# A change to a kernel

A Trainium2 kernel in raw Bass. Each change is traced through the code before it is run; then its result is given, and at the end why.

## The kernel

This version passes the check below. Parts that the changes do not touch are left out, as marked.

~~~python
import numpy as np
from contextlib import ExitStack
import concourse.bass as bass
from concourse import mybir
def build_block(nc, t, out):
    fp32 = mybir.dt.float32
    fp32r = mybir.dt.float32r
    ALU = mybir.AluOpType
    ACT = mybir.ActivationFunctionType
    AX = mybir.AxisListType
    B, L, D = t["x"].shape
    P = 128
    H, HD = 16, 32
    MLP = t["W1"].shape[1]
    KD = D // P
    KM = MLP // P
    CH = 512
    NCH = L // CH
    TT = CH // P
    NG = H * HD // P
    GH = P // HD
    KT = L // P
# ... lines 23 to 25 left out
    NC = B * NCH
    RAW = 3 * D // 2
# ... lines 28 to 30 left out
    PARTS = 3 * HD
    ROWS = PARTS + 2
    NU = B * NG * NCH
# ... lines 34 to 47 stand in the diff
    NPC = KM // HB
    TR, SIDE, MM = (0, 1), 2, (3, 4, 5, 6, 7)
    SMAX, ST, PV_BANK, DEN_BANK = (0, 1, 2), (3, 4, 5), 6, 7
    ACC, TR2, UP = (0, 1, 2, 3), (4, 5), (6, 7)
    whole = ExitStack()
    with whole:
        def sem(name):
            return whole.enter_context(nc.semaphore(name))
        def sems(name, n):
            return [sem(f"{name}{i}") for i in range(n)]
# ... lines 58 to 83 left out
        ident = keep("ident", [P, P])
        ones = keep("ones", [P, HD])
        cols = keep("cols", [P, 64])
# ... lines 87 to 96 stand in the diff
        qk_out = [s1(f"qk_out{i}", [P, 2, CH], fp32r) for i in range(3)]
        v_out = [s1(f"v_out{i}", [P, D]) for i in range(3)]
        bv = s1("bv", [P, D])
        stats = s1("stats", [P, TT, 6])
        moments = s1("moments", [P, TT, 2])
        inv_std = s1("inv_std", [P, TT])
        s0 = Region()
        wt = [s0(f"wt{i}", [P, KD, 3 * D]) for i in range(2)]
# ... lines 105 to 111 stand in the diff
        ln_tmp = [s0(f"ln_tmp{i}", [P, KD, B]) for i in range(2)]
        s0.close()
# ... lines 114 to 125 left out
        early = Region(top=True)
# ... lines 127 to 129 left out
        v_group = [early("v_group0", [P, KT, P])]
        q_stack[0] = early("q_stack0", [ROWS, GH, CH], fp32r)
        max_part = early("max_part", [P, N_MAX])
# ... lines 133 to 149 stand in the diff
        gated = [project_region(f"gated{i}", [P, D]) for i in range(2)]
        gates = [s2("gates_other", [P, D]), project_region("gates_last", [P, D])]
        den_turned = project_region("den_turned", [P, CH])
        den_inv = project_region("den_inv", [P, CH // HD])
        weighted = [project_region(f"weighted{i}", [P, CH]) for i in range(2)]
        last = Region(top=True)
# ... lines 156 to 189 left out
        psum = whole.enter_context(nc.psum_tensor("psum", [P, 8, 512], fp32))
        qk_dram = nc.dram_tensor("qk_parts", (B, 2, 2 * D, L), fp32, kind="Internal").ap()
        v_dram = nc.dram_tensor("v_rows", (B, L, D), fp32, kind="Internal").ap()
# ... lines 193 to 198 stand in the diff
        pe_feat, dve_full, act_feat, dve_lo = (sem("pe_feat"), sem("dve_full"), sem("act_feat"),
                                               sem("dve_lo"))
        pe_proj1, act_qk, dve_evict1 = sem("pe_proj1"), sem("act_qk"), sem("dve_evict1")
        pe_side, side_free, dve_side, dve_rows = (sem("pe_side"), sem("side_free"),
# ... lines 203 to 209 stand in the diff
        a_wproj = sem("a_wproj")
        pe_smax, dve_smax, dve_gather = sem("pe_smax"), sem("dve_smax"), sem("dve_gather")
        dve_neghi = sem("dve_neghi")
        pe_st, act_exp, pe_pv, act_weighted = (sem("pe_st"), sem("act_exp"), sem("pe_pv"),
                                               sem("act_weighted"))
        pool_sum, pe_den, dve_turned, dve_recip, dve_spread, dve_attn = (
            sem("pool_sum"), sem("pe_den"), sem("dve_turned"), sem("dve_recip"),
            sem("dve_spread"), sem("dve_attn"))
        act_ahi, pool_alo, pe_proj2, dve_gated = (sem("act_ahi"), sem("pool_alo"),
# ... lines 219 to 224 stand in the diff
        dve_norm2, act_sqrt2, dve_xn2 = sem("dve_norm2"), sem("act_sqrt2"), sem("dve_xn2")
        pe_tr2, dve_full2, act_h2, dve_lo2 = (sem("pe_tr2"), sem("dve_full2"), sem("act_h2"),
                                              sem("dve_lo2"))
        pe_up, act_g, act_ghi, dve_glo, pe_down = (sem("pe_up"), sem("act_g"), sem("act_ghi"),
                                                   sem("dve_glo"), sem("pe_down"))
        dve_y2, dve_x2, act_sq, dve_rms, act_rms = (sem("dve_y2"), sem("dve_x2"), sem("act_sq"),
                                                    sem("dve_rms"), sem("act_rms"))
        dve_out, pool_out, pool_bias = sem("dve_out"), sem("pool_out"), sem("pool_bias")
        pool_eps = sem("pool_eps")
        pe_end, dve_end_y, dve_end_x, act_end_sq, act_end_root = (
            sem("pe_end"), sem("dve_end_y"), sem("dve_end_x"), sem("act_end_sq"),
# ... lines 236 to 247 stand in the diff
            sp.dma_start(cond[:, :], t["cond"]).then_inc(a_cond, 16)
            sp.dma_start(x_bufs[0][:, :, :], x_chunk(0)).then_inc(a_x[0], 16)
            for name, at, n in (("bt", 0, 24), ("g1", 24, 4), ("be1", 28, 4), ("g2", 32, 4),
                                ("be2", 36, 4), ("bqkv", 40, 8), ("b1", 48, KM)):
# ... lines 252 to 258 stand in the diff
            for k in range(KD):
                sp.wait_ge(act_wsplit, k + 1)
                sp.wait_ge(pool_wsplit, k + 1)
# ... lines 262 to 269 left out
            for c in range(NC):
# ... lines 271 to 275 left out
                for j in range(2 * KD):
                    n = c * 2 * KD + j
                    sp.wait_ge(act_qk, n + 1)
                    sp.wait_ge(dve_evict1, c * 12 + j + 1)
                    sp.dma_start(
                        qk_dram[b, :, j * P:(j + 1) * P, half * CH:(half + 1) * CH]
                        .rearrange("s p t -> p s t"),
# ... lines 283 to 289 stand in the diff
                    sp.wait_ge(dve_evict1, c * 12 + 8 + i + 1)
                    sp.dma_start(v_dram[b, at:at + P, :],
                                 v_out[n % 3][:, :]).then_inc(a_v[n % 3], 16)
# ... lines 293 to 295 left out
        def sp_side(sp, k):
            if k in (2, 3):
                half = k - 2
                bt_at, bias = ((2 * D, "bproj"), (5 * D, "b2"))[half]
                if half:
                    sp.wait_ge(a_rows, 16)
                for n, src in enumerate((t["bt"][bt_at:bt_at + D], t[bias][0:D])):
                    sp.dma_start(row_bias[:, n, :],
                                 src.partition_broadcast(B)).then_inc(a_rowb, 16)
                sp.wait_ge(dve_rows, 2 * half + 2)
                sp.dma_start(rows_dram[2 * half:2 * half + 2, :, :].rearrange("n b d -> b n d"),
                             rows[:, :, :]).then_inc(a_rows, 16)
            elif k == 5:
                sp.wait_ge(side_free, 4)
                sp.wait_ge(act_wsplit, 2 * KD)
                sp.wait_ge(pool_wsplit, 2 * KD)
                sp.wait_ge(a_rows, 32)
                sp.dma_start(wp[:, :, :],
                             t["w_proj"].rearrange("(r p) c -> p r c", p=P)).then_inc(a_wp, 16)
                sp.dma_start(cq[:, :], t["cond"]).then_inc(a_cq, 16)
                for n, src in enumerate((t["b_proj"][0:D], t["b_proj"][D:2 * D],
                                         t["rms_weight"])):
                    sp.dma_start(out_bias[:, n, :],
                                 src.partition_broadcast(B)).then_inc(a_ob, 16)
            elif k == 40:
                sp.wait_ge(dve_rows, 7)
                sp.dma_start(rows_dram[4:6, :, :].rearrange("n b d -> b n d"),
                             emb[:, :, :]).then_inc(a_rows, 16)
        def sp_early_load(sp, j):
# ... lines 325 to 333 left out
            elif j == 3:
                for i in range(3):
# ... lines 336 to 342 stand in the diff
            at = D + g * P
# ... lines 344 to 368 left out
                             m[:, :].bitcast(fp32)).then_inc(a_m[u % 3], 16)
# ... lines 370 to 376 stand in the diff
                if between:
                    between()
                pe.matmul(dst, lh, rh, start=n == 0, stop=False)
                pe.matmul(dst, lh, rl, start=False, stop=False)
                last = pe.matmul(dst, ll, rh, start=False, stop=n == len(terms) - 1)
            return last
        def pe_setup_part(pe):
            pe.wait_ge(act_silu, 1)
            pe.wait_ge(pool_const, 2)
            for k in range(KD):
                i = pe.transpose(psum[:, MM[0], k * B:(k + 1) * B], silu[:, k * P:(k + 1) * P],
                                 ident[0:B, 0:B])
            i.then_inc(pe_setup, 1)
# ... lines 390 to 405 stand in the diff
            if f == 0:
                pe.wait_ge(dve_xn, c + 1)
            if n >= 2:
                pe.wait_ge(dve_full, n - 1)
            for i in range(TT):
# ... lines 411 to 425 stand in the diff
                pe.wait_ge(side_free, 4)
                pe.wait_ge(pool_const, 4)
                pe.wait_ge(dve_side, 9)
                pe.matmul(psum[:, SIDE, 0:1], ones_sq[:, :], small[:, 0:1], start=True,
                          stop=True).then_inc(pe_side, 1)
            elif k is not None and k >= 15 and k <= 36 and k % 3 == 0:
                r = k // 3 - 5
                pe.wait_ge(side_free, 5 + r)
                pe.wait_ge(dve_side, 12 + 5 * (r + 1))
                for kk in range(KD):
                    i = pe.transpose(psum[:, SIDE, kk * P:(kk + 1) * P],
                                     wp[:, r, kk * P:(kk + 1) * P], ident[:, :])
                i.then_inc(pe_side, 1)
            elif k == 39:
                pe.wait_ge(side_free, 13)
                pe.wait_ge(dve_side, 62)
                for kk in range(KD):
                    i = pe.transpose(psum[:, SIDE, kk * B:(kk + 1) * B],
                                     cq[:, kk * P:(kk + 1) * P], ident[0:B, 0:B])
                i.then_inc(pe_side, 1)
            elif k == 40:
                for n in range(2):
                    pe.wait_ge(side_free, 14 + n)
                    for kk in range(KD):
                        i = pe.matmul(psum[0:B, SIDE, :], cqT[:, kk, :],
                                      wpT[:, kk, n * D:(n + 1) * D], start=kk == 0,
                                      stop=kk == KD - 1)
                    i.then_inc(pe_side, 1)
# ... lines 454 to 473 left out
        def pe_send_max(pe, at, u):
            pe.wait_ge(dve_smax, at.turn - 2)
            pe.wait_ge(dve_gather, u + 1)
            pe.transpose(psum[0:GH * TT, SMAX[at.turn % 3], 0:P], max_q[:, :],
                         ident[:, :]).then_inc(pe_smax, 1)
# ... lines 479 to 510 stand in the diff
                                  lo[:, k, :]) for k in range(KD)]
                    else:
                        if last and j == 2 * KD:
                            pe_send_max(pe, at, 0)
# ... lines 515 to 540 stand in the diff
                    act.wait_ge(pe_proj1, c * 12 + j + 1)
                    if n == 0:
# ... lines 543 to 556 stand in the diff
                        act.activation(wpT[:, :, r * P:(r + 1) * P],
                                       psum[:, SIDE, :].rearrange("p (k d) -> p k d", k=KD),
                                       ACT.Copy).then_inc(side_free, 1)
# ... lines 560 to 570 stand in the diff
            if c >= 2 and f == 0:
                act.wait_ge(pe_proj1, (c - 1) * 12)
            act.activation(hT[c % 2][0][:, f, :], h_full[n % 2][:, :],
                           ACT.Copy).then_inc(act_feat, 1)
# ... lines 575 to 628 left out
        def dve_feature_lo(dve, c, f):
            n = c * KD + f
            if c >= 2 and f == 0:
                dve.wait_ge(pe_proj1, (c - 1) * 12)
            dve.wait_ge(act_feat, n + 1)
# ... lines 634 to 641 stand in the diff
                dve.wait_ge(pe_side, k + 1)
# ... lines 643 to 749 left out
        def dve_send_max(dve, at, u):
# ... lines 751 to 753 left out
            bank = SMAX[at.turn % 3]
# ... lines 755 to 757 left out
            dve.scalar_tensor_tensor(negmax_lo[:, :], psum[0:GH * TT, bank, 0:P], -1.0,
                                     negmax_hi[:, :].bitcast(fp32), ALU.mult,
# ... lines 760 to 767 stand in the diff
# ... lines 768 to 774 left out
            def early(count):
                for _ in range(count):
                    if at.n < N_MAX + LEAD:
                        dve_maximum(dve, at)
            for c in range(NC):
                last = c == NC - 1
# ... lines 781 to 798 stand in the diff
                    if j == 1 and not last:
                        dve_normalise(dve, c + 1)
                    if j >= KD and not last:
# ... lines 802 to 806 left out
                for i in range(TT):
                    n = c * TT + i
                    if last:
                        early(KD)
                    dve.wait_ge(pe_proj1, c * 12 + 8 + i + 1)
                    if n == 0:
# ... lines 813 to 819 stand in the diff
            pool.wait_ge(pool_const, 1)
# ... lines 821 to 826 stand in the diff
                    pool.wait_ge(act_wsplit, n * KD + k + 1)
                    cut = slice(n * RAW, (n + 1) * RAW)
                    pool.tensor_tensor(wqkv_lo[:, k, cut], wqkv_raw[k][:, :],
# ... lines 830 to 885 left out
        def pe_score(pe, u, kt, h):
            G = u // NCH
            n = (u * KT + kt) * GH + h
            if kt == 0 and h == 0:
                pe.wait_ge(a_m[u % 3], 32 * (u // 3 + 1))
# ... lines 891 to 896 stand in the diff
            G = u // NCH
            pe.wait_ge(act_exp, (u * KT + kt + 1) * GH)
            if kt == 0:
# ... lines 900 to 922 stand in the diff
# ... lines 923 to 928 left out
            left, right = ((hi, wproj_hi), (hi, wproj_lo), (lo, wproj_hi))[kind]
# ... lines 930 to 933 left out
        def pe_project(pe, n, bank):
# ... lines 935 to 941 stand in the diff
                    if what == "s":
                        pe_score(pe, u, *divmod(scores, GH))
# ... lines 944 to 962 left out
        def act_project(act, n):
# ... lines 964 to 970 left out
            act.activation(attn_hi[n % 2][:, :, :], attn[b % 2][:, :, i * P:(i + 1) * P],
                           ACT.Copy).then_inc(act_ahi, 1)
        def act_weigh(act, u):
            act.wait_ge(pe_pv, KT * (u + 1))
            if u >= 2:
# ... lines 976 to 1004 stand in the diff
                        act_weigh(act, u - 1)
# ... lines 1006 to 1012 stand in the diff
# ... lines 1013 to 1033 left out
        def dve_gate(dve, n, bank):
# ... lines 1035 to 1039 left out
                dve.wait_ge(a_gated[n % 2], 16 * (n // 2))
# ... lines 1041 to 1051 stand in the diff
                        dve_maximum(dve, at)
# ... lines 1053 to 1064 left out
        def pool_project(pool, n):
# ... lines 1066 to 1068 left out
                pool.wait_ge(pe_proj2, n - 1)
# ... lines 1070 to 1075 stand in the diff
            pool.wait_ge(dve_wprojlo, 1)
            for i in range(3):
                pool.wait_ge(a_qk[i], 16 * ((NC * 8 + 2 - i) // 3))
                pool.wait_ge(a_v[i], 16 * ((NC * 4 + 2 - i) // 3))
# ... lines 1080 to 1099 stand in the diff
        def tail_bank(n):
            return SMAX[(FIRST_TAIL + n - TAIL[0]) % 3]
# ... lines 1102 to 1118 left out
        def act_weights(act, m):
            view, _, hi, _ = weight_view(m)
            act.wait_ge(a_wr[m % 3], 16 * (m // 3 + 1))
            act.activation(hi[:, :, :], view, ACT.Copy).then_inc(act_w12, 1)
        def pool_weights(pool, m):
            view, _, hi, lo = weight_view(m)
# ... lines 1125 to 1156 left out
                load_weights(sp, m)
# ... lines 1158 to 1164 stand in the diff
# ... lines 1165 to 1172 left out
        def pe_tail(pe):
            at = TAIL[0]
            for kt in range(KT - PV_LAG, KT):
                pe_values(pe, NU - 1, kt)
# ... lines 1177 to 1185 stand in the diff
                pe_project(pe, tile, tail_bank(tile))
                if n in (6, 7):
                    pe_transpose_h(pe, 0, (2 * n - 12, 2 * n - 11))
        def act_tail(act):
            act_project(act, TAIL[0])
# ... lines 1191 to 1197 stand in the diff
            act_weights(act, 1)
# ... lines 1199 to 1209 left out
        def dve_tail(dve):
            at = TAIL[0]
            dve_gate(dve, at - 1, DEN_BANK)
            dve_gate(dve, at, tail_bank(at))
            dve_gate(dve, at + 1, tail_bank(at + 1))
            dve_turn(dve, NU - 1)
# ... lines 1216 to 1222 stand in the diff
                if n == 3:
# ... lines 1224 to 1229 left out
        def pool_residual_part(pool, c, k):
# ... lines 1231 to 1233 left out
            if what == 0:
                pool.wait_ge(a_x1[c % 2], 16 * (c // 2 + 1))
                pool.wait_ge(a_g1b, 16 * (c // NCH + 1))
                pool.tensor_tensor(o, o,
                                   gate1_bias[:, :].unsqueeze(1).to_broadcast([P, TT // 2, D]),
                                   ALU.add).then_inc(pool_x1, 1)
            else:
                pool.wait_ge(a_gr, 16 * (c + 1))
                pool.wait_ge(pool_x1, 4 * c + half + 1)
# ... lines 1243 to 1252 stand in the diff
            pool_project(pool, TAIL[6])
# ... lines 1254 to 1313 left out
        def pe_up_tile(pe, c, i):
            piece, at = divmod(i, HB)
            cut = slice(at * P, (at + 1) * P)
# ... lines 1317 to 1344 left out
        def pe_down_products(pe, n, m):
# ... lines 1346 to 1348 left out
            cut = slice(m * P, (m + 1) * P)
# ... lines 1350 to 1668 left out
~~~

## The check

Each version is built for the chip and then run in the instruction-level simulator with its race detector on. The run must end, and the outputs must be finite and agree with the reference within bounds. A version can fail by a data race, a semaphore race, a deadlock, NaN or inf, wrong values, a read of memory that it has not written, or a refusal by the build. The simulator fills memory that was never written with NaN and refuses most reads of bytes that still belong to an earlier tile. The race detector takes semaphore waits and drains, with what follows from them, as order. Queue order serves between TensorE's matmuls and transposes, except in the row-tile case below; on another engine it does not order a compute instruction's write after an earlier compute instruction's read, whatever the distance. It also counts as data races, when nothing orders them, two engines on one PSUM bank and 32-partition quadrant, reads included; two matmuls from different row tiles of one tiling mode into one bank and quadrant; and two Pool instructions in which different Q7 cores both read or both write the same 16 partitions, the cores being counted from each operand's start partition. A wait on an engine's compute instruction covers its earlier compute instructions. Most reads of SBUF or PSUM bytes last written under another tensor's name are refused, padding included.

## Change 1, to the kernel above

~~~diff
--- before.py
+++ after.py
@@ -34,14 +34,14 @@
     NGRP = B * NG
     PER_B = NG * NCH
     N_MAX = GH * TT * NCH
-    ORDER = ("sgmsmsmsmDsmsmmssmasVDmssmsmmswDVtmrmmspssmVVV!n"
-             "VssmjmjmjjsjmsmssmjmjsmsjmjssmsmjsjmsmmjsssmmVV")
+    ORDER = ("smsmsmgsmwVVsmmmasssmVsmsmsmsmsDssmsmsmsmsmVmsm"
+             "ssmmsmsVtDrpnVVV!mssjmjmjsmjmjssmsjmjsmsjmjjmjj")
     LAST = KT - 1
     SUMMED = KT - 2
-    AHEAD = 0
-    LEAD = N_MAX + AHEAD - ORDER.split("!")[0].count("m")
+    LEAD = N_MAX - ORDER.split("!")[0].count("m")
     PV_LAG = 2
-    RING = 6
+    ROUND_TILES = (0, 1, 4)
+    BEFORE = {0: 1, 1: 4, 4: 0}
     PROJ_LAG = PER_B + 1
     TAIL = list(range(NU - PROJ_LAG, B * KT))
     HB = 2
@@ -87,10 +87,10 @@
         ln_scale = keep("ln_scale", [P, 2, KD, B])
         ln_shift = keep("ln_shift", [P, 2, KD, B])
         s1 = Region()
+        x_bufs = [s1(f"x_in{i}", [P, TT, D]) for i in range(2)]
+        xn = s1("xn", [P, TT, D])
         wqkv_hi = s1("wqkv_hi", [P, KD, 3 * D], fp32r)
         wqkv_lo = s1("wqkv_lo", [P, KD, 3 * D], fp32r)
-        x_bufs = [s1(f"x_in{i}", [P, TT, D]) for i in range(2)]
-        xn = s1("xn", [P, TT, D])
         h_full = [s1(f"h_full{i}", [P, CH]) for i in range(2)]
         hT = [(s1(f"hT_hi{i}", [P, KD, CH], fp32r), s1(f"hT_lo{i}", [P, KD, CH], fp32r))
               for i in range(2)]
@@ -105,7 +105,9 @@
         wqkv_raw = [s0(f"wqkv_raw{i}", [P, RAW]) for i in range(KD)]
         cond = s0("cond", [B, D])
         silu = s0("silu", [B, D])
-        siluT = s0("siluT", [P, KD, B])
+        siluT = s0("siluT", [P, KD, HD])
+        ln_rows = s0("ln_rows", [P, 2, D])
+        fold = s0("fold", [P, B])
         vec_rows = s0("vec_rows", [64, P])
         row_bias = s0("row_bias", [B, 2, D])
         rows = s0("rows", [B, 2, D])
@@ -133,17 +135,18 @@
         max_q = early("max_q", [P, GH * TT])
         negmax_hi = early("negmax_hi", [GH * TT, P], fp32r)
         negmax_lo = early("negmax_lo", [GH * TT, P], fp32r)
-        prob_sum = [early("prob_sum0", [P, GH, CH])]
+        probs_round = [early("probs_round0", [P, GH, CH])]
         wproj_hi = wproj_region("wproj_hi", [P, KD, D], fp32r)
         wproj_lo = wproj_region("wproj_lo", [P, KD, D], fp32r)
         s1.close()
         s2 = Region()
         project_region = Region(top=True)
+        probs_round += [s2(f"probs_round{i}", [P, GH, CH]) for i in (1, 2)]
+        probs_own = {kt: s2(f"probs{kt}", [P, GH, CH]) for kt in range(KT)
+                     if kt not in ROUND_TILES}
         k_stack.append(s2("k_stack1", [ROWS, GH, L], fp32r))
         q_stack.append(s2("q_stack2", [ROWS, GH, CH], fp32r))
         v_group.append(s2("v_group1", [P, KT, P]))
-        prob_sum.append(s2("prob_sum1", [P, GH, CH]))
-        probs = [s2(f"probs{i}", [P, GH, CH]) for i in range(RING)]
         attn = [s2("attn_other", [P, NG, L]), project_region("attn_last", [P, NG, L])]
         attn_hi = [project_region(f"attn_hi{i}", [P, NG, P], fp32r) for i in range(2)]
         attn_lo = [project_region(f"attn_lo{i}", [P, NG, P], fp32r) for i in range(2)]
@@ -193,6 +196,8 @@
         gated_dram = nc.dram_tensor("gated_attention", (B, L, D), fp32, kind="Internal").ap()
         rows_dram = nc.dram_tensor("cond_rows", (6, B, D), fp32, kind="Internal").ap()
         pool_const, pool_wsplit, pool_ones = sem("pool_const"), sem("pool_wsplit"), sem("pool_ones")
+        pool_pad, dve_fold, pe_rows, act_rows = (sem("pool_pad"), sem("dve_fold"), sem("pe_rows"),
+                                                 sem("act_rows"))
         act_silu, pe_setup, dve_setup = sem("act_silu"), sem("pe_setup"), sem("dve_setup")
         act_wsplit, act_sqrt1 = sem("act_wsplit"), sem("act_sqrt1")
         dve_norm1, dve_xn, dve_ln = sem("dve_norm1"), sem("dve_xn"), sem("dve_ln")
@@ -203,7 +208,7 @@
                                                   sem("dve_side"), sem("dve_rows"))
         act_wprojhi, dve_wprojlo = sem("act_wprojhi"), sem("dve_wprojlo")
         a_cond, a_vec, a_bv, a_wtg = sem("a_cond"), sem("a_vec"), sem("a_bv"), sem("a_wt_gate")
-        a_wt, a_wraw, a_x = sems("a_wt", 2), sems("a_wraw", KD), sems("a_x", 2)
+        a_wt, a_wraw, a_x = sems("a_wt", 3), sems("a_wraw", KD), sems("a_x", 2)
         a_qk, a_v = sems("a_qk", 3), sems("a_v", 3)
         a_rowb, a_rows, a_wp, a_cq, a_ob = (sem("a_row_bias"), sem("a_rows"), sem("a_wp"),
                                             sem("a_cq"), sem("a_out_bias"))
@@ -219,6 +224,7 @@
                                                   sem("pe_proj2"), sem("dve_gated"))
         a_k, a_q, a_m, a_vg = sems("a_k", 2), sems("a_q", 3), sems("a_m", 3), sems("a_vg", 2)
         a_gated, a_g = sems("a_gated", 2), sems("a_g", 2)
+        a_merge = sems("a_merge", 2)
         a_wr, act_w12, pool_w12 = sems("a_wr", 3), sem("act_w12"), sem("pool_w12")
         a_x1, a_g1b, a_r3, a_y = sems("a_x1", 2), sem("a_gate1_bias"), sem("a_rows3"), sems("a_y", 2)
         a_gr, pool_x1 = sem("a_gated_read"), sem("pool_x1")
@@ -236,12 +242,22 @@
             sem("act_end_root"))
         dve_end_inv, dve_end_out, pool_end_out, a_end = (
             sem("dve_end_inv"), sem("dve_end_out"), sem("pool_end_out"), sems("a_end", TT))
+        def bank1(n):
+            return MM[(n + 3) % 5]
         def side_step(c, j):
             return None if j in (1, 2) else c * 6 + {0: 0}.get(j, j - 2)
+        def side_load(step):
+            return None if step is None else step - 8 if step < 19 else step - 14
+        def side_part(step):
+            if step is None or step < 10:
+                return None
+            return step - 8 if step < 13 else step - 14 if step >= 19 else None
         def piece_of(n):
             return (n + 1) * P > RAW
-        def slot(u, kt):
-            return (u * KT + kt) % RING
+        def probs(u, kt):
+            if kt in ROUND_TILES:
+                return probs_round[(u + ROUND_TILES.index(kt)) % 3]
+            return probs_own[kt]
         def sums_done(u, kt):
             return (SUMMED - 1) * u + max(kt, 1)
         def sp_stage1(sp):
@@ -252,7 +268,8 @@
                 sp.dma_start(vec_rows[at:at + n, :],
                              t[name][0:n * P].rearrange("(n p) -> n p", p=P)).then_inc(a_vec, 16)
             wt_view = t["Wt"].rearrange("(k p) n -> p k n", p=P)
-            sp.dma_start(wt[0][:, :, 0:2 * D], wt_view[:, :, 0:2 * D]).then_inc(a_wt[0], 16)
+            sp.dma_start(wt[0][:, :, 0:D], wt_view[:, :, 0:D]).then_inc(a_wt[0], 16)
+            sp.dma_start(wt[0][:, :, D:2 * D], wt_view[:, :, D:2 * D]).then_inc(a_wt[2], 16)
             for k in range(KD):
                 sp.dma_start(wqkv_raw[k][:, :],
                              t["Wqkv"][k * P:(k + 1) * P, 0:RAW]).then_inc(a_wraw[k], 16)
@@ -283,7 +300,7 @@
                         qk_out[n % 3][:, :, :].bitcast(fp32)).then_inc(a_qk[n % 3], 16)
                     if c == NC - 2:
                         sp_early_load(sp, j)
-                    sp_side(sp, side_step(c, j))
+                    sp_side(sp, side_load(side_step(c, j)))
                 for i in range(TT):
                     n = c * TT + i
                     at = half * CH + i * P
@@ -336,7 +353,7 @@
                     sp.wait_ge(a_v[i], 16 * ((2 * TT + 2 - i) // 3))
                 load_values(sp, 0)
             elif j == 4:
-                sp.dma_start(prob_sum[0][:, :, :],
+                sp.dma_start(probs_round[0][:, :, :],
                              t["Wproj"].rearrange("(k p) n -> p k n", p=P)).then_inc(a_wproj, 16)
         def load_keys(sp, G):
             b, g = divmod(G, NG)
@@ -370,7 +387,7 @@
         def ring_of_send(u):
             if u == 0:
                 return N_MAX
-            return min(N_MAX * (u + 1) + AHEAD, N_MAX * NU) + u
+            return N_MAX * (u + 1) + u
         def three_pass(pe, dst, terms, between=None):
             last = None
             for n, (lh, ll, rh, rl) in enumerate(terms):
@@ -390,16 +407,31 @@
             pe.wait_ge(a_vec, 7 * 16)
             pe.transpose(psum[:, MM[1], 0:64], vec_rows[:, :],
                          ident[0:64, 0:64]).then_inc(pe_setup, 1)
+        def pe_norm_rows(pe, half, n):
+            if half == 0:
+                pe.wait_ge(dve_setup, 1)
+                pe.wait_ge(a_wt[(0, 2)[n]], 16)
+                bank = MM[2 + n]
+            else:
+                pe.wait_ge(a_wt[1], 16)
+                if n:
+                    pe.wait_ge(act_rows, 3)
+                else:
+                    pe.wait_ge(side_free, 1)
+                bank = SIDE
+            for k in range(KD):
+                i = pe.matmul(psum[k * HD:(k + 1) * HD, bank, :], siluT[:, k, :],
+                              wt[half][:, k, n * D:(n + 1) * D], start=True, stop=True)
+            i.then_inc(pe_rows, 1)
         def pe_norm_vectors(pe, half):
-            pe.wait_ge(dve_setup, 1)
-            pe.wait_ge(a_wt[half], 16)
-            if half:
-                pe.wait_ge(side_free, 1)
-            for j in range(2 * KD):
-                for k in range(KD):
+            pe.wait_ge(dve_fold, 1)
+            for n in range(2):
+                pe.wait_ge(act_rows, 2 * half + (n + 1 if half == 0 else 2))
+                for f in range(KD):
+                    j = n * KD + f
                     i = pe.matmul(psum[:, SIDE, j * B:(j + 1) * B],
-                                  wt[half][:, k, j * P:(j + 1) * P], siluT[:, k, :],
-                                  start=k == 0, stop=k == KD - 1)
+                                  ln_rows[:, n, f * P:(f + 1) * P], fold[:, :], start=True,
+                                  stop=True)
             i.then_inc(pe_side, 1)
         def pe_features(pe, c, f):
             n = c * KD + f
@@ -411,15 +443,18 @@
                 tr = pe.transpose(psum[:, TR[n % 2], i * P:(i + 1) * P],
                                   xn[:, i, f * P:(f + 1) * P], ident[:, :])
             tr.then_inc(pe_feat, 1)
-        def pe_side_work(pe, k):
-            if k == 1:
+        def pe_side_work(pe, step):
+            k = side_part(step)
+            if step in (7, 8):
+                pe_norm_rows(pe, 1, step - 7)
+            elif step == 9:
                 pe_norm_vectors(pe, 1)
             elif k in (2, 3):
                 half = k - 2
                 pe.wait_ge(a_wtg, 16)
                 pe.wait_ge(side_free, k)
                 for kk in range(KD):
-                    i = pe.matmul(psum[0:B, SIDE, :], siluT[:, kk, :],
+                    i = pe.matmul(psum[0:B, SIDE, :], siluT[:, kk, 0:B],
                                   wt[half][:, kk, 2 * D:3 * D], start=kk == 0, stop=kk == KD - 1)
                 i.then_inc(pe_side, 1)
             elif k == 11:
@@ -479,32 +514,34 @@
             at.turn += 1
         def pe_stage1(pe, at):
             pe_setup_part(pe)
+            for n in range(2):
+                pe_norm_rows(pe, 0, n)
+            pe.wait_ge(pool_const, 2)
+            for f in range(2):
+                pe_features(pe, 0, f)
             pe_norm_vectors(pe, 0)
-            pe.wait_ge(pool_const, 2)
-            for f in range(KD):
+            for f in range(2, KD):
                 pe_features(pe, 0, f)
             def early():
                 if at.n < N_MAX + LEAD:
                     pe_maximum(pe, at)
+            pe_first_products(pe)
             for c in range(NC):
                 hi, lo = hT[c % 2]
                 last = c == NC - 1
-                if last:
-                    pe.wait_ge(dve_full, NC * KD)
-                    pe.wait_ge(side_free, 16)
                 for j in range(3 * KD):
                     n = c * 3 * KD + j
-                    if j == 0:
+                    if j == 0 and c:
                         pe.wait_ge(act_feat, (c + 1) * KD)
                         pe.wait_ge(dve_lo, (c + 1) * KD)
-                    if n < len(MM):
-                        if n < 2:
-                            pe.wait_ge(dve_setup, n + 1)
-                    else:
+                    if n >= len(MM):
                         pe.wait_ge(dve_evict1, n - len(MM) + 1)
-                    if c == 0 and j in (0, 6):
-                        pe.wait_ge(act_wsplit, KD if j == 0 else 2 * KD)
-                        pe.wait_ge(pool_wsplit, KD if j == 0 else 2 * KD)
+                    if c == 0 and j == 6:
+                        pe.wait_ge(act_wsplit, 2 * KD)
+                        pe.wait_ge(pool_wsplit, 2 * KD)
+                    if last and j == 1:
+                        pe.wait_ge(dve_full, NC * KD)
+                        pe.wait_ge(side_free, 16)
                     if j < 2 * KD:
                         cut = slice(j * P, (j + 1) * P)
                         terms = [(wqkv_hi[:, k, cut], wqkv_lo[:, k, cut], hi[:, k, :],
@@ -515,26 +552,50 @@
                         cut = slice((j - 2 * KD) * P, (j - 2 * KD + 1) * P)
                         terms = [(hi[:, k, cut], lo[:, k, cut], wqkv_hi[:, k, 2 * D:3 * D],
                                   wqkv_lo[:, k, 2 * D:3 * D]) for k in range(KD)]
-                    three_pass(pe, psum[:, MM[n % 5], :], terms,
-                               early if last else None).then_inc(pe_proj1, 1)
+                    if n >= len(MM):
+                        three_pass(pe, psum[:, bank1(n), :], terms,
+                                   early if last and j else None).then_inc(pe_proj1, 1)
                     if KD <= j < 2 * KD and not last:
                         pe_features(pe, c + 1, j - KD)
                     if j < 2 * KD:
                         pe_side_work(pe, side_step(c, j))
+        def pe_first_products(pe):
+            hi, lo = hT[0]
+            pe.wait_ge(dve_setup, 2)
+            pe.wait_ge(act_rows, 2)
+            for k in range(KD):
+                pe.wait_ge(act_feat, k + 1)
+                pe.wait_ge(dve_lo, k + 1)
+                pe.wait_ge(act_wsplit, k + 1)
+                pe.wait_ge(pool_wsplit, k + 1)
+                for j in range(len(MM)):
+                    cut = slice(j * P, (j + 1) * P)
+                    left, right, out = wqkv_hi[:, k, cut], hi[:, k, :], psum[:, bank1(j), :]
+                    pe.matmul(out, left, right, start=k == 0, stop=False)
+                    pe.matmul(out, left, lo[:, k, :], start=False, stop=False)
+                    i = pe.matmul(out, wqkv_lo[:, k, cut], right, start=False, stop=k == KD - 1)
+                    if k == KD - 1:
+                        i.then_inc(pe_proj1, 1)
         def act_stage1(act):
             act.wait_ge(a_cond, 16)
             act.activation(silu[:, :], cond[:, :], ACT.Silu).then_inc(act_silu, 1)
+            act_norm_rows(act, 0, 0)
             act_sqrt(act, 0)
-            act_split_wqkv(act, 0)
-            for f in range(KD):
+            act_norm_rows(act, 0, 1)
+            for k in range(KD - 1):
+                act_split_wqkv(act, 0, k)
+            act_feature(act, 0, 0)
+            act_split_wqkv(act, 0, KD - 1)
+            for f in range(1, KD):
                 act_feature(act, 0, f)
-            act_split_wqkv(act, 1)
+            for k in range(KD):
+                act_split_wqkv(act, 1, k)
             for c in range(NC):
                 last = c == NC - 1
                 if last:
                     act.wait_ge(a_wproj, 16)
                     act.wait_ge(side_free, 16)
-                    act.activation(wproj_hi[:, :, :], prob_sum[0][:, :, :],
+                    act.activation(wproj_hi[:, :, :], probs_round[0][:, :, :],
                                    ACT.Copy).then_inc(act_wprojhi, 1)
                 for j in range(2 * KD):
                     n = c * 2 * KD + j
@@ -543,14 +604,17 @@
                         act.wait_ge(dve_setup, 2)
                     if n >= 3:
                         act.wait_ge(a_qk[n % 3], 16 * (n // 3))
-                    act.activation(qk_out[n % 3][:, 0, :], psum[:, MM[(c * 12 + j) % 5], :],
+                    act.activation(qk_out[n % 3][:, 0, :], psum[:, bank1(c * 12 + j), :],
                                    ACT.Identity,
                                    bias=cols[:, BQK + j:BQK + j + 1]).then_inc(act_qk, 1)
                     if j == 1 and not last:
                         act_sqrt(act, c + 1)
                     if j >= KD and not last:
                         act_feature(act, c + 1, j - KD)
-                    k = side_step(c, j)
+                    step = side_step(c, j)
+                    k = side_part(step)
+                    if step in (7, 8):
+                        act_norm_rows(act, 1, step - 7)
                     if k is not None and 15 <= k <= 36 and k % 3 == 0:
                         r = k // 3 - 5
                         act.wait_ge(pe_side, 6 + r)
@@ -560,11 +624,16 @@
         def act_sqrt(act, c):
             act.wait_ge(dve_norm1, 4 * (c + 1))
             act.activation(inv_std[:, :], inv_std[:, :], ACT.Sqrt).then_inc(act_sqrt1, 1)
-        def act_split_wqkv(act, n):
-            for k in range(KD):
-                act.wait_ge(a_wraw[k], 16 * (n + 1))
-                act.activation(wqkv_hi[:, k, n * RAW:(n + 1) * RAW], wqkv_raw[k][:, :],
-                               ACT.Copy).then_inc(act_wsplit, 1)
+        def act_norm_rows(act, half, n):
+            act.wait_ge(pe_rows, 2 * half + n + 1)
+            if half:
+                act.wait_ge(pe_side, 1)
+            act.activation(ln_rows[:, n, :], psum[:, SIDE if half else MM[2 + n], :],
+                           ACT.Copy).then_inc(act_rows, 1)
+        def act_split_wqkv(act, n, k):
+            act.wait_ge(a_wraw[k], 16 * (n + 1))
+            act.activation(wqkv_hi[:, k, n * RAW:(n + 1) * RAW], wqkv_raw[k][:, :],
+                           ACT.Copy).then_inc(act_wsplit, 1)
         def act_feature(act, c, f):
             n = c * KD + f
             act.wait_ge(dve_full, n + 1)
@@ -634,8 +703,9 @@
             dve.tensor_tensor(hT[c % 2][1][:, f, :], h_full[n % 2][:, :],
                               hT[c % 2][0][:, f, :].bitcast(fp32),
                               ALU.subtract).then_inc(dve_lo, 1)
-        def dve_side_work(dve, k):
-            if k == 1:
+        def dve_side_work(dve, step):
+            k = side_part(step)
+            if step == 9:
                 dve_norm_vectors(dve, 1)
             elif k in (2, 3):
                 half = k - 2
@@ -760,8 +830,12 @@
                                      ALU.subtract).then_inc(dve_smax, 1)
             at.turn += 1
         def dve_stage1(dve, at):
+            dve.wait_ge(pool_const, 2)
+            dve.tensor_reduce(fold[:, :], ident[:, :].rearrange("p (k b) -> p b k", b=HD)[:, 0:B, :],
+                              axis=AX.X, op=ALU.add).then_inc(dve_fold, 1)
             dve.wait_ge(pe_setup, 1)
-            dve.tensor_copy(siluT[:, :, :], psum[:, MM[0], 0:KD * B]
+            dve.wait_ge(pool_pad, 1)
+            dve.tensor_copy(siluT[:, :, 0:B], psum[:, MM[0], 0:KD * B]
                             .rearrange("p (k b) -> p k b", k=KD)).then_inc(dve_setup, 1)
             dve.wait_ge(pe_setup, 2)
             dve.tensor_copy(cols[:, :], psum[:, MM[1], 0:64]).then_inc(dve_setup, 1)
@@ -781,18 +855,18 @@
                 if last:
                     dve.wait_ge(a_wproj, 16)
                     dve.wait_ge(act_wprojhi, 1)
-                    dve.tensor_tensor(wproj_lo[:, :, :], prob_sum[0][:, :, :],
+                    dve.tensor_tensor(wproj_lo[:, :, :], probs_round[0][:, :, :],
                                       wproj_hi[:, :, :].bitcast(fp32),
                                       ALU.subtract).then_inc(dve_wprojlo, 1)
                 for j in range(2 * KD):
                     n = c * 2 * KD + j
-                    if last:
+                    if last and j:
                         early(KD)
                     dve.wait_ge(act_qk, n + 1)
                     if n >= 3:
                         dve.wait_ge(a_qk[n % 3], 16 * (n // 3))
                     o = qk_out[n % 3]
-                    dve.scalar_tensor_tensor(o[:, 1, :], psum[:, MM[(c * 12 + j) % 5], :],
+                    dve.scalar_tensor_tensor(o[:, 1, :], psum[:, bank1(c * 12 + j), :],
                                              cols[:, BQK + j:BQK + j + 1],
                                              o[:, 0, :].bitcast(fp32), ALU.add,
                                              ALU.subtract).then_inc(dve_evict1, 1)
@@ -813,7 +887,7 @@
                         dve.wait_ge(a_bv, 16)
                     if n >= 3:
                         dve.wait_ge(a_v[n % 3], 16 * (n // 3))
-                    dve.tensor_tensor(v_out[n % 3][:, :], psum[:, MM[(c * 12 + 8 + i) % 5], :],
+                    dve.tensor_tensor(v_out[n % 3][:, :], psum[:, bank1(c * 12 + 8 + i), :],
                                       bv[:, :], ALU.add).then_inc(dve_evict1, 1)
         def pool_stage1(pool):
             pool.memset(ident[:, :], 0.0).then_inc(pool_const, 1)
@@ -821,6 +895,7 @@
             pool.affine_select(out=ident[:, :], in_=ident[:, :], compare_op=ALU.not_equal,
                                fill=1.0, base=0, pattern=[[-1, P]],
                                channel_multiplier=1).then_inc(pool_const, 1)
+            pool.memset(siluT[:, :, :], 0.0).then_inc(pool_pad, 1)
             pool.memset(ones[:, :], 1.0).then_inc(pool_const, 1)
             for n in range(2):
                 for k in range(KD):
@@ -891,6 +966,8 @@
                 pe.wait_ge(pool_ones, min(G, 1) + 1)
             if n >= 3:
                 pe.wait_ge(act_exp, n - 2)
+            else:
+                pe.wait_ge(dve_evict1, NC * 12 - 4 + n)
             pe.matmul(psum[:, ST[n % 3], :], k_stack[G % 2][0:ROWS, h, kt * P:(kt + 1) * P],
                       q_stack[u % 3][0:ROWS, h, :], start=True, stop=True).then_inc(pe_st, 1)
         def pe_values(pe, u, kt):
@@ -900,23 +977,27 @@
                 pe.wait_ge(a_vg[G % 2], 16 * (G // 2 + 1))
                 if u:
                     pe.wait_ge(act_weighted, u)
+                else:
+                    pe.wait_ge(dve_evict1, NC * 12)
             for h in range(GH):
                 i = pe.matmul(psum[h * HD:(h + 1) * HD, PV_BANK, :],
                               v_group[G % 2][:, kt, h * HD:(h + 1) * HD],
-                              probs[slot(u, kt)][:, h, :], start=kt == 0, stop=kt == LAST)
+                              probs(u, kt)[:, h, :], start=kt == 0, stop=kt == LAST)
             i.then_inc(pe_pv, 1)
         def pe_denominators(pe, u, n):
-            term = prob_sum[u % 2] if n == 2 else probs[slot(u, SUMMED + n)]
             if n == 0:
                 if u - PROJ_LAG >= 0:
                     pe.wait_ge(dve_gated, u - PROJ_LAG + 1)
                 elif u:
                     pe.wait_ge(dve_attn, u)
-            if n == 2:
                 pe.wait_ge(pool_sum, sums_done(u, SUMMED - 1))
+                term = probs(u, 0)
+            else:
+                pe.wait_ge(a_merge[u % 2], 16 * (u // 2 + 1))
+                term = probs(u, LAST)
             for h in range(GH):
                 i = pe.matmul(psum[h * HD:(h + 1) * HD, DEN_BANK, :], ones[:, :], term[:, h, :],
-                              start=n == 0, stop=n == 2)
+                              start=n == 0, stop=n == 1)
             i.then_inc(pe_den, 1)
         def pe_project_product(pe, n, bank, m):
             hi, lo = attn_hi[n % 2], attn_lo[n % 2]
@@ -935,7 +1016,6 @@
             for m in range(3 * KD):
                 pe_project_product(pe, n, bank, m)
         def pe_attention(pe, at):
-            pe.wait_ge(dve_evict1, NC * 12)
             for u in range(NU):
                 scores, values, dens, products = 0, 0, 0, 0
                 for what in ORDER:
@@ -976,29 +1056,42 @@
                 act.wait_ge(dve_attn, u - 1)
             act.activation(weighted[u % 2][:, :], psum[:, PV_BANK, :],
                            ACT.Copy).then_inc(act_weighted, 1)
+        def act_wait_for_stage1(act, kt):
+            if kt == 0:
+                act.wait_ge(dve_wprojlo, 1)
+            elif kt == 1:
+                act.wait_ge(dve_xn, NC)
+                act.wait_ge(pe_feat, NC * KD)
+            elif kt == 4:
+                act.wait_ge(pe_proj1, NC * 12)
+                act.wait_ge(dve_evict1, NC * 12)
+                for i in range(3):
+                    act.wait_ge(a_qk[i], 16 * ((NC * 8 + 2 - i) // 3))
+                    act.wait_ge(a_v[i], 16 * ((NC * 4 + 2 - i) // 3))
+        def act_wait_for_buffer(act, u, kt):
+            act.wait_ge(pe_pv, u * KT + kt + 1)
+            if kt == 0:
+                act.wait_ge(pe_den, 2 * u + 1)
+            elif kt < SUMMED:
+                act.wait_ge(pool_sum, sums_done(u, kt))
+            elif kt == SUMMED:
+                act.wait_ge(a_merge[u % 2], 16 * (u // 2 + 1))
+            else:
+                act.wait_ge(pe_den, 2 * u + 2)
         def act_attention(act):
-            act.wait_ge(pe_proj1, NC * 12)
-            act.wait_ge(dve_evict1, NC * 12)
-            for i in range(3):
-                act.wait_ge(a_qk[i], 16 * ((NC * 8 + 2 - i) // 3))
-                act.wait_ge(a_v[i], 16 * ((NC * 4 + 2 - i) // 3))
             for u in range(NU):
                 tile = u - PROJ_LAG
                 scores = 0
                 for what in ORDER:
                     if what == "s":
                         kt, h = divmod(scores, GH)
-                        k = u * KT + kt
-                        if h == 0 and k >= RING:
-                            pu, pk = divmod(k - RING, KT)
-                            act.wait_ge(pe_pv, k - RING + 1)
-                            if pk >= SUMMED:
-                                act.wait_ge(pe_den, 3 * pu + pk - SUMMED + 1)
-                            else:
-                                act.wait_ge(pool_sum, sums_done(pu, pk))
-                        n = k * GH + h
+                        if h == 0 and u == 0:
+                            act_wait_for_stage1(act, kt)
+                        elif h == 0:
+                            act_wait_for_buffer(act, u - 1, BEFORE.get(kt, kt))
+                        n = (u * KT + kt) * GH + h
                         act.wait_ge(pe_st, n + 1)
-                        act.activation(probs[slot(u, kt)][:, h, :], psum[:, ST[n % 3], :],
+                        act.activation(probs(u, kt)[:, h, :], psum[:, ST[n % 3], :],
                                        ACT.Exp, scale=SCALE).then_inc(act_exp, 1)
                         scores += 1
                     elif what == "w" and u:
@@ -1006,7 +1099,13 @@
                     elif what == "a" and tile >= 0:
                         act_project(act, tile)
         def dve_turn(dve, u):
-            dve.wait_ge(pe_den, 3 * (u + 1))
+            if u == 0:
+                dve.wait_ge(pe_proj1, NC * 12)
+                dve.wait_ge(dve_evict1, NC * 12)
+                for i in range(3):
+                    dve.wait_ge(a_qk[i], 16 * ((NC * 8 + 2 - i) // 3))
+                    dve.wait_ge(a_v[i], 16 * ((NC * 4 + 2 - i) // 3))
+            dve.wait_ge(pe_den, 2 * (u + 1))
             if u:
                 dve.wait_ge(dve_recip, u)
             dve.transpose(den_turned[:, :], psum[:, DEN_BANK, :]).then_inc(dve_turned, 1)
@@ -1041,11 +1140,6 @@
             dve.tensor_tensor(gated[n % 2][:, :], psum[:, bank, :], gates[b % 2][:, :],
                               ALU.mult).then_inc(dve_gated, 1)
         def dve_attention(dve, at):
-            dve.wait_ge(pe_proj1, NC * 12)
-            dve.wait_ge(dve_evict1, NC * 12)
-            for i in range(3):
-                dve.wait_ge(a_qk[i], 16 * ((NC * 8 + 2 - i) // 3))
-                dve.wait_ge(a_v[i], 16 * ((NC * 4 + 2 - i) // 3))
             for u in range(NU):
                 for what in ORDER:
                     if what == "m":
@@ -1070,6 +1164,11 @@
             pool.tensor_tensor(attn_lo[n % 2][:, :, :], attn[b % 2][:, :, i * P:(i + 1) * P],
                                attn_hi[n % 2][:, :, :].bitcast(fp32),
                                ALU.subtract).then_inc(pool_alo, 1)
+        def pool_merge(pool, u):
+            pool.wait_ge(act_exp, KT * (u + 1) * GH)
+            pool.wait_ge(pe_pv, KT * (u + 1))
+            pool.dma_start(out=probs(u, LAST)[:, :, :], in_=probs(u, SUMMED)[:, :, :],
+                           accum_op=ALU.add).then_inc(a_merge[u % 2], 16)
         def pool_attention(pool):
             pool.wait_ge(pe_proj1, NC * 12)
             pool.wait_ge(dve_evict1, NC * 12)
@@ -1080,20 +1179,17 @@
             pool.memset(k_stack[1][PARTS:ROWS, :, :].bitcast(fp32), 1.0).then_inc(pool_ones, 1)
             pool.wait_ge(pool_ones, 2)
             for u in range(NU):
-                total = prob_sum[u % 2]
+                if u:
+                    pool_merge(pool, u - 1)
+                total = probs(u, 0)
                 for kt in range(1, SUMMED):
                     pool.wait_ge(act_exp, (u * KT + kt + 1) * GH)
                     if kt == 1:
-                        if u >= 2:
-                            pool.wait_ge(pe_den, 3 * (u - 1))
-                        pool.tensor_tensor(total[:, :, :], probs[slot(u, 0)][:, :, :],
-                                           probs[slot(u, 1)][:, :, :],
-                                           ALU.add).then_inc(pool_sum, 1)
+                        pool.wait_ge(pe_pv, u * KT + 1)
                     else:
                         pool.wait_ge(pool_sum, sums_done(u, kt - 1))
-                        pool.tensor_tensor(total[:, :, :], total[:, :, :],
-                                           probs[slot(u, kt)][:, :, :],
-                                           ALU.add).then_inc(pool_sum, 1)
+                    pool.tensor_tensor(total[:, :, :], total[:, :, :], probs(u, kt)[:, :, :],
+                                       ALU.add).then_inc(pool_sum, 1)
                     if kt == 1 and u - PROJ_LAG >= 0:
                         pool_project(pool, u - PROJ_LAG)
         FIRST_TAIL = ring_of_send(NU - 1) + 1
@@ -1158,7 +1254,7 @@
         def sp_tail(sp):
             store_gated(sp, TAIL[0] - 1)
             store_gated(sp, TAIL[0])
-            sp.wait_ge(pe_den, 3 * NU)
+            sp.wait_ge(pe_den, 2 * NU)
             sp.wait_ge(pool_sum, sums_done(NU - 1, SUMMED - 1))
             sp.wait_ge(act_weighted, NU)
             sp.wait_ge(dve_gated, TAIL[0] + 1)
@@ -1177,9 +1273,8 @@
             pe.wait_ge(dve_smax, FIRST_TAIL)
             pe_project(pe, at, tail_bank(at))
             pe_denominators(pe, NU - 1, 0)
+            pe_project(pe, at + 1, tail_bank(at + 1))
             pe_denominators(pe, NU - 1, 1)
-            pe_project(pe, at + 1, tail_bank(at + 1))
-            pe_denominators(pe, NU - 1, 2)
             for n, tile in enumerate(TAIL[2:], 2):
                 if n >= 3:
                     pe.wait_ge(dve_gated, tile - 2)
@@ -1191,7 +1286,7 @@
             act_weigh(act, NU - 1)
             for n in (1, 2, 3, 4):
                 act_project(act, TAIL[n])
-            act.wait_ge(pe_den, 3 * NU)
+            act.wait_ge(pe_den, 2 * NU)
             act.wait_ge(pool_sum, sums_done(NU - 1, SUMMED - 1))
             act_weights(act, 0)
             act_project(act, TAIL[5])
@@ -1216,7 +1311,7 @@
             dve_recip_columns(dve, NU - 1)
             dve_spread_columns(dve, NU - 1)
             dve_normalise_attention(dve, NU - 1)
-            dve.wait_ge(pe_den, 3 * NU)
+            dve.wait_ge(pe_den, 2 * NU)
             dve.wait_ge(pool_sum, sums_done(NU - 1, SUMMED - 1))
             for n, tile in enumerate(TAIL[2:], 2):
                 dve_gate(dve, tile, tail_bank(tile))
@@ -1243,10 +1338,11 @@
                 pool.tensor_tensor(o, o, xn_mlp[:, at, :], ALU.add).then_inc(pool_x1, 1)
         def pool_tail(pool):
             pool_project(pool, TAIL[0])
+            pool_merge(pool, NU - 1)
             for n in (1, 2, 3, 4):
                 pool_project(pool, TAIL[n])
                 pool_residual_part(pool, 0, n - 1)
-            pool.wait_ge(pe_den, 3 * NU)
+            pool.wait_ge(pe_den, 2 * NU)
             pool.wait_ge(act_weighted, NU)
             pool_project(pool, TAIL[5])
             pool_weights(pool, 0)
~~~

### Trace

1. The hunks in diff order.
- Constants: new `ORDER`, `LEAD`, `ROUND_TILES`, `BEFORE`; `AHEAD` and `RING` are gone.
- `s1` puts `x_bufs` and `xn` first. `s0` gets a wider `siluT`, plus `ln_rows` and `fold`.
- `prob_sum` and the ring of six become `probs_round` (3) and `probs_own` (5).
- Semaphores: `pool_pad`, `dve_fold`, `pe_rows`, `act_rows`, `a_merge` (2) and a third `a_wt`.
- Helpers: `bank1`, `side_load`, `side_part`, `probs(u, kt)`. SP splits the `wt[0]` load and calls `sp_side(sp, side_load(...))`.
- PE: `pe_norm_rows`, folded `pe_norm_vectors`, `pe_first_products`, moved waits, two denominator terms.
- ACT: `act_norm_rows`, per-k split, new buffer waits. DVE: fold, pad wait, stage-1 waits moved to `dve_turn`.
- Pool: pad memset, in-place sums, `pool_merge` by accumulating DMA. The tails use `2 * NU`.

2. Sizes. D=512, KD=4, GH=4. `ORDER` has 32 `s`, so KT=8, L=1024, NCH=2, N_MAX=32. It also has 32 `m`, 8 `V`, 2 `D` and 12 `j`, with 22 `m` before `!`, so LEAD=10. The counts agree with the loops. B is not printed. `pe_score` waits `NC * 12 - 4 + n` before bank 3+n; product NC*12-5+n sits in that bank under `MM[(n + 3) % 5]` only if NC is 1 mod 5. NC is also even, and k=40 is now step 54, so NC=16 and B=8 fit.

3. Does the space still close, with B=8?
- `s1`: 16384+8192+49152+4096+32768+12288+6144+2048+96+32+16 = 131216 bytes.
- `s0`: 49152+12288+2048+2048+512+4096+32+512+4096+4096+256 = 79136 bytes.
- The printed keeps are 512+128+256+256+256 = 1408 bytes.

The sum is 211760, against about 208 KiB = 212992 in the Trainium skill's SBUF page. It fits by a little over 1,000 bytes; keeps in lines 58 to 83 would be unseen.

4. Folded norm vectors. `pool.memset(siluT...)` precedes `dve.wait_ge(pool_pad, 1)` and the DVE copy, and PE waits `dve_setup` 1, so all 32 columns are written. The four matmuls write quadrants 0 to 3 of one bank, each with `start=True`. The PSUM page clears bits per bank and quadrant, so they do not disturb each other. `fold[p, b]` is 1 where p % 32 == b, so the second matmul sums the four k parts. Half 0 uses banks 5 and 6; half 1 uses SIDE, with PE waiting `act_rows` 3 then 4. ACT waits `pe_side` 1 before rewriting `ln_rows`. This closes.

5. First products. `bank1(0..4)` = 6, 7, 3, 4, 5. The setup reads of banks 3 and 4 are covered by `dve_setup` 2, those of 5 and 6 by `act_rows` 2. Each k waits its feature and split, and columns up to 640 lie below RAW=768. ACT splits k=0..2, does feature 0, splits k=3, then does features 1..3. None of these needs a first product, so there is no cycle.

6. Attention start. Scores 0, 1, 2 wait `dve_evict1` 188, 189, 190, for products 187, 188, 189 in banks 3, 4, 5. The first value waits for 192, covering bank 6, and `DEN_BANK` comes later still. In SBUF, round1 covers `x_in0`, round2 `x_in1`, `probs2` `xn`, and `probs3` the first 8 KiB of `wqkv_hi`. Does kt=3 lack a wait? `act.wait_ge(pe_st, 13)` covers the earlier PE reads, since matmuls complete in program order by the TensorE page. It closes.

7. Rotation. For u=5, `probs(5,0)` is round[2], last held by `probs(4,1)`; `probs(5,1)` is round[0], last held by `probs(4,4)`; `probs(5,4)` is round[1], last held by `probs(4,0)`. `BEFORE` names exactly these. kt=4 needs `pe_den` 9, from the first `D` after 13 scores. kt=7 needs `pe_den` 10, from the second `D` after 24 scores. The final unit's `D` calls are in `pe_tail`.

8. Merge. `pool_merge` waits for all exps and `pe_pv` of its unit. The next kt=6 write waits `a_merge`, and the next kt=7 write waits a `pe_den` whose PE product waited `a_merge`. The in-place sum waits `pe_pv` of kt=0 first. Merge u+2 follows merge u through those waits, so its two semaphores are sound.

9. Side schedule. `side_step` gives c*6 + {0,1,2,3,4,5} for j = 0,3,4,5,6,7. `side_part` gives 2, 3, 4 at steps 10, 11, 12, nothing at 13 to 18, then 5 at step 19 and 40 at step 54. Is `side_load` also one-to-one? Its line is `step - 8 if step < 19 else step - 14`.
- Step 10 gives 2, step 11 gives 3, step 12 gives 4.
- Step 13 (c=2, j=3) gives 5.
- Steps 14 to 18 give 6 to 10.
- Step 19 (c=3, j=3) gives 19-14 = 5 again.
- Steps 20 to 24 repeat 6 to 10, which have no SP branch. Step 54 gives 40 once.

So `elif k == 5` in `sp_side` runs twice.

10. What orders the two runs? The branch waits `side_free` 4, `act_wsplit` 8, `pool_wsplit` 8 and `a_rows` 32, all already true at the second run. It does not wait for `a_wp`, `a_cq` or `a_ob`. Both runs issue `sp.dma_start(wp[:, :, :], ...)`, the `cq` load and three `out_bias` loads into the same bytes. On the printed lines, SP waits between them for evictions only. The DMA page says two DMAs on one queue are not ordered and only the completion semaphore orders them. Could DVE have waited `a_wp` and passed that order on through `dve_evict1`? `dve_side_work` takes `side_part`, which is None for steps 13 to 18, and k=5 begins only at step 19. The lines after `k in (2, 3)` are left out, so a wait inside k=4 would be unseen, but step 12 precedes the first load at step 13. If it did wait there, every later `dve_evict1` would need DVE past it, and SP waits for one of them before step 13, so the two would deadlock.

11. Would such an early wait save the version? PE transposes read `wp` from k=15, and the `out_bias` and `cq` loads are also repeated. The second load completes at an unspecified time after step 19, while a reader that waited for the first 16 is already free to read. The second write of `wp` is unordered against such a reader at step 19. The doubled increments also let a wait of 16 on `a_cq` be met by a mixture.

12. Weighing. The attention rotation, merge and banks close; the space sum is tight but fits on the printed lines. The repeated k=5 load is certain on every schedule: steps 13 and 19 both occur. Its data are identical, so values would stay right, but the second write of `wp` races with readers. The mixed semaphore counts are a second fault of the same cause. The forecast is a data race.

Verdict before the run: it fails with a data race (chance of passing: 10 in 100).

### Result

The version failed with a data race.

~~~text
RaceCondition: Single-core race (core 0)
WRITE(wp_91) without proper synchronization with prior op READ(wp_91) which is DVE instruction #160, but this WRITE is only synchronized with DVE instructions through #159. The current op is SDMA packets on HWDGE queue of SP (qSPDynamicHW) engines 0,1,2,3,4,5,6,7,8,9,10,11,12,13,14,15 (#77 on engine 0).
Prior Instruction I-10197 : DVE TensorReduce wait:S[pool_wsplit]>=8 out=[dt.float32@small_98_set+8:[[16, 128], [1, 1]]] in=[dt.float32@wp_91_set:[[4096, 128], [1, 512]]] op=AluOpType.add axis=AxisListType.X apply_absolute_value=True  update:S[dve_side]++1
Current Instruction I-364 :  SP DMACopy wait:S[a_rows]>=32 out=[dt.float32@wp_91_set:[[4096, 128], [512, 8], [1, 512]]] in=[dt.float32@in_w_proj_set:[[512, 128], [65536, 8], [1, 512]]] queue=qSPDynamicHW mode=Copy oob_is_err=True cce_op=AluOpType.bypass single_packet=False ant_dge_precooked=True  update:S[a_wp]+=16
~~~

## Trying a fix

Steps 9 and 10: SP I-364 is the second `k == 5` load of `wp_91`, at step 19, after DVE #160 (I-10197) read it; its order reaches #159. Step 13 must load alone. Separately, `early` skipping `j == 0` leaves 28 maxima before send 0, which needs `N_MAX`, 32.

~~~diff
--- before.py
+++ after.py
@@ -248,5 +248,5 @@
             return None if j in (1, 2) else c * 6 + {0: 0}.get(j, j - 2)
         def side_load(step):
-            return None if step is None else step - 8 if step < 19 else step - 14
+            return None if step is None else step - 8 if step < 20 else step - 14
         def side_part(step):
             if step is None or step < 10:
@@ -549,4 +549,6 @@
                     else:
                         if last and j == 2 * KD:
+                            while at.n < N_MAX:
+                                pe_maximum(pe, at)
                             pe_send_max(pe, at, 0)
                         cut = slice((j - 2 * KD) * P, (j - 2 * KD + 1) * P)
@@ -862,5 +864,5 @@
                     n = c * 2 * KD + j
                     if last and j:
-                        early(KD)
+                        early(2 * KD if j == 2 * KD - 1 else KD)
                     dve.wait_ge(act_qk, n + 1)
                     if n >= 3:
~~~

Step 19 now gives 11, without an SP branch, so `k == 5` runs only at step 13 and `k == 40` only at step 54. The last chunk issues 28 + 4 = 32 maxima on both engines before send 0, and the remaining 10 fit in the 16 calls afterwards. The DVE send stands in left-out lines, likely after its `j` loop. The failing run never reached attention, so a fault in the buffer rotation or the merge may still show. Chance of passing: 62 in 100.

The patched version passed the check.

The run confirms that one load at step 13 and 32 maxima before send 0 pass the check; the patched version was not run on a chip. It cures the fault and keeps the early load and the skipped `j == 0`. No run tested the two hunks for the maxima alone. "Step 13 must load alone" is too strong: loading at step 19, where `side_part` gives 5, is another candidate, which was not run. The position of the DVE send was a guess at left-out lines.

## Why change 1 failed

The rule that decides the case is this: a DMA write must be ordered, by waits and what follows from them, after another engine's earlier read of the same bytes. The waits of the `k == 5` branch name counts reached before the first load, so they cannot cover a reader of that load. The kernel before the change passed `side_step` directly, whose values never repeat.

The second fault has a rule of its own: a send may follow only when all the maxima that it gathers have been issued. Before the change `j == 0` also counted, which made 32. The gather's own lines are left out, so this fault is inferred from `N_MAX`; no run shows it.

Chip harm is unclear. Reloading the same `w_proj` bytes changes nothing, but `pe_side_work` transposes `wp` after five DVE steps per row, so those left-out lines may rewrite it in place. A late reload would then restore raw weights. Not run.

The trace in hindsight. The forecast of a data race was right, and step 9 decided it. Recounted: the space sum 211760, the 13 and 24 scores before the two `D`s, the 22 `m`s before `!`, and the rotation for u=5 all hold.

Step 2's "The counts agree with the loops" holds for the letters of `ORDER` but is false for the maxima before send 0. With `early if last and j`, PE issues four maxima in each of products j=1 to 7, which is 28, while `ring_of_send(0)` is `N_MAX`, 32. The patched version adds the missing four on both engines. The trace missed this second fault; how it would show was not run.

Step 12's "Its data are identical, so values would stay right" rests on left-out DVE lines that might rewrite `wp`. Step 10's claim that the two writes are unordered is not borne out: the message names a DVE read instead, the reader kind of step 11. The runs settle that the build accepts the space. Step 11's doubled increments on `a_wp` and `a_cq` are absent from the patched version, which loads once.

To carry over. When a change remaps a schedule through a piecewise offset, list its values on both sides of the breakpoint and check that a step which issues a load occurs only once, or that the repeat is ordered after the earlier load and the buffer's readers. When it skips an iteration, recount whatever that iteration supplied.
